# A change to a kernel

A Trainium2 kernel in raw Bass. Each change is traced through the code before it is run; then its result is given, and at the end why.

## The inputs

The reference program's inputs, by name, type and shape:

~~~text
x: float32 [4, 1024, 256]
ctx_1024: float32 [4, 154, 256]
mask_1x1xSxS2_bk0: bool [1, 1, 1024, 154]
L0_xattn_Wq: float32 [256, 256]
L0_xattn_Wk: float32 [256, 256]
L0_xattn_Wv: float32 [256, 256]
L0_xattn_Wo: float32 [256, 256]
L0_xattn_bo: float32 [256]
L0_ffn_weight: float32 [256, 256]
L0_ffn_bias: float32 [256]
~~~

## The kernel

This version passes the check below. Parts that the changes do not touch are left out, as marked.

~~~python
from contextlib import ExitStack
import concourse.bass as bass
from concourse import mybir
ALU = mybir.AluOpType
ACT = mybir.ActivationFunctionType
X = mybir.AxisListType.X
XY = mybir.AxisListType.XY
F32 = mybir.dt.float32
F16 = mybir.dt.float16
BF16 = mybir.dt.bfloat16
F8 = mybir.dt.float8e4
I32 = mybir.dt.int32
U8 = mybir.dt.uint8
RMAX = bass.bass_isa.ReduceOp.max
P = 128
H = 16
DK = 16
NP = H // 2
G = H // 4
T = 4
R = P * T
LW = 32
KR = 97 + H
KM = 97
NEG = -60000.0
EPS = 1e-5
RS = 64.0
SB = 2
MB = 3
ZX = 10
ZX_0 = 10
ZC = 14
LAG = 3
NU = T * NP
EARLY = 26
WITH = (1, 2, 3, 2, 1, 2, 1, 3, 1, 2, 3, 2, 5, 2, 2, 0, 0, 0, 0, 0)
WITH_0 = (0, 0, 2, 2, 2, 2, 2, 3, 2, 2, 3, 2, 5, 3, 2, 0, 0, 0, 0, 0)
MZ = 15
CH = 5
NC = G * CH
def units(with_z, z, part=0, parts=1):
    lo, n = sum(with_z[:z]), with_z[z]
    return range(lo + n * part // parts, lo + n * (part + 1) // parts)
def at(k, per, plus=0):
    return k[0] * (2 * per) + (k[1] * per + plus)
def ahead(k, d):
    n = k[1] + d
    return (k[0] + n // 2, n % 2)
def first(k, d=0):
    return isinstance(k[0], int) and 2 * k[0] + k[1] - d < 0
def xattn_ffn(nc, x, ctx, mask, wq, wk, wv, wo, bo, wf, bf, out):
    B, S, D = x.shape
    SK = ctx.shape[1]
    C = D // P
    L = SK - P
    KP = P + LW
    CT = SK // 2
    NB = B * S // R
    VB = H * LW + G * P
    ST = S // R
# ... lines 61 to 64 left out
    q_dram = nc.dram_tensor("q_dram", (2, 2, D, R), F16, kind="Internal").ap()
    k_dram = nc.dram_tensor("k_dram", (2, D, B * KP), F16, kind="Internal").ap()
    s_dram = nc.dram_tensor("s_dram", (H * R,), F32, kind="Internal").ap()
    r_dram = nc.dram_tensor("r_dram", (2, H * R), F16, kind="Internal").ap()
    with ExitStack() as stack:
        def sb(name, shape, dt):
            return stack.enter_context(nc.sbuf_tensor(name, shape, dt))
        def sem(name):
            return stack.enter_context(nc.semaphore(name))
# ... lines 74 to 110 left out
        m_t = sb("m_t", [H, R], F16)
        p_t = sb("p_t", [P, 2, CH, R], F32)
        o_t = sb("o_t", [P, 2, G, R], F32)
        sums = sb("sums", [P, R * H // P], F32)
# ... lines 115 to 133 left out
        NW = C * D
# ... lines 135 to 146 left out
        ps = stack.enter_context(nc.psum_tensor("ps", [P, 8, 512], F32))
        SC, OB, MX, GP = 0, SB, SB + 1, SB + 1 + MB
# ... lines 149 to 207 left out
        exp_done = sem("exp_done")
        pv_done = sem("pv_done")
        ot_out = sem("ot_out")
# ... lines 211 to 237 left out
        LAST = (B - 1, 1)
        block = stack.enter_context(nc.Block())
        @block.sync
        def _(sp):
            def load_x_a(k):
                if not first(k, 2):
                    sp.wait_ge(xn_ready, at(k, 1, -1))
                sp.sem_inc(past_sp, 1)
                sp.dma_start(x_a[:, k[1]], x_rows[bass.ds(at(k, 1), 1)].rearrange("s p t c -> p (s t) c")
                             ).then_inc(x_a_in[k[1]], 16)
            def send_q(k):
                sp.wait_ge(qhi_out, at(k, C, C))
                sp.wait_ge(qlo_out, at(k, C, C))
                for n, part in enumerate((q_hi, q_lo)):
                    sp.dma_start(q_dram[k[1], n].rearrange("(c p) r -> p c r", p=P), part[:]).then_inc(q_sent, 16)
            def stack_q(k, half):
                sp.wait_ge(q_sent, at(k, 32, 32))
                if not first(k, 2):
                    sp.sem_inc(past_sp, 1)
                    sp.wait_ge(sc_done, at(k, NC, (half - 3) * NC // 2))
                for n, part in enumerate((0, 0, 1)):
                    sp.dma_start(q_st[32 * n:32 * n + 32, k[1], 4 * half:4 * half + 4],
                                 q_dram[k[1], part].rearrange("(p d) r -> d p r", d=32)[:, 4 * half:4 * half + 4]
                                 ).then_inc(q_stacked[k[1]][half], 16)
            def stack_m(k):
                sp.wait_ge(mt_out, at(k, 1, 1))
                sp.dma_start(q_st[KM:KR, k[1]], m_t[:, None, :].to_broadcast([H, NP, R])).then_inc(m_stacked[k[1]], 16)
            def outputs(k, g):
                sp.wait_ge(ot_out, at(k, G, g + 1))
                if g == 0 and not first(k, 2):
                    sp.sem_inc(past_sp, 1)
                    sp.wait_ge(at_ready, at(k, C, -C))
                sp.dma_start(a_raw[64 * (g % 2):64 * (g % 2) + 64, k[1], g // 2], o_t[0:P:2, k[1], g]
                             ).then_inc(a_in[k[1]], 16)
            def gather_sums(k):
                sp.wait_ge(ot_out, at(k, G, G))
                sp.dma_start(s_dram.rearrange("(g i r) -> i g r", i=4, r=R), o_t[1:P:32, k[1]]
                             ).then_inc(sums_sent, 16)
                sp.wait_ge(sums_sent, at(k, 16, 16))
                if not first(k, 1):
                    sp.sem_inc(past_sp, 1)
                    sp.wait_ge(recip, at(k, 1))
                sp.dma_start(sums[:, :], s_dram.rearrange("(p w) -> p w", p=P)).then_inc(sums_in, 16)
            def send_reciprocals(k):
                sp.wait_ge(rs_split, at(k, 2, 2))
                sp.dma_start(r_dram.rearrange("i (p w) -> p i w", p=P), rs_16[:]).then_inc(rs_sent, 16)
                sp.wait_ge(rs_sent, at(k, 16, 16))
                if not first(k, 1):
                    sp.sem_inc(past_sp, 1)
                    sp.wait_ge(rs_spread, at(k, C))
                sp.dma_start(rs_row[:, :], r_dram.rearrange("i (h r) -> (i h) r", r=R)).then_inc(rsrow_in, 16)
            def keys_of(b):
                return k_all[:].rearrange("r p s b k -> r (p s) (b k)")[:, :, bass.ds(b * KP, KP)]
            def half_of(keys, half):
                return keys[:, NP * half:NP * half + NP]
            def k_max_for(b, half):
                sp.dma_start(half_of(k_max[:].rearrange("r p s k -> r (p s) k"), half), half_of(keys_of(b), half)
                             ).then_inc(kmax_in[half], 16)
            def k_now_for(b, half):
                sp.dma_start(half_of(k_now[:].rearrange("r p s k -> r (p s) k"), half), half_of(keys_of(b), half)
                             ).then_inc(know_in[half], 16)
            def v_now_for(b, half):
                W = VB // 4
                sp.dma_start(v_now[:].rearrange("p (m n) -> p m n", m=2)[:, :, W * half:W * half + W],
                             v_all[:].rearrange("p b (m n) -> p (b m) n", m=2)[:, bass.ds(b * 2, 2),
                                                                              W * half:W * half + W]
                             ).then_inc(vnow_in[half], 16)
# ... lines 305 to 365 left out
            def step(k, more=2, back=True):
                j, n, a = ahead(k, -1), ahead(k, 1), ahead(k, 2)
                if more > 1 and not first(k, 2):
                    load_x_a(a)
                if more > 0 and not first(k, 1):
                    stack_q(n, 1)
                if back and k[1] == 0:
                    sp.wait_ge(sc_done, at(k, NC))
                    sp.sem_inc(past_sp, 1)
                    k_now_for(k[0], 1)
                if back:
                    outputs(j, 3)
                    gather_sums(j)
                if back and k[1] == 0:
                    sp.wait_ge(pv_done, at(k, G))
                    sp.sem_inc(past_sp, 1)
                    v_now_for(k[0], 1)
                outputs(k, 0)
                if back:
                    send_reciprocals(j)
                if more > 1 and k[1] == 0:
                    sp.wait_ge(max_done, at(n, NU, NU // 2))
                    sp.sem_inc(past_sp, 1)
                    k_max_for(a[0], 0)
                if more > 0 and k[1] == 1:
                    sp.wait_ge(sc_done, at(k, NC, NC // 2))
                    sp.sem_inc(past_sp, 1)
                    k_now_for(n[0], 0)
                if more > 1:
                    send_q(a)
                outputs(k, 1)
                if more > 0 and k[1] == 1:
                    sp.wait_ge(pv_done, at(k, G, G // 2))
                    sp.sem_inc(past_sp, 1)
                    v_now_for(n[0], 0)
                if more > 0:
                    stack_m(n)
                if more > 1:
                    stack_q(a, 0)
                if more > 1 and k[1] == 0:
                    sp.wait_ge(max_done, at(n, NU, NU))
                    sp.sem_inc(past_sp, 1)
                    k_max_for(a[0], 1)
                outputs(k, 2)
# ... lines 410 to 451 left out
            def load_x_c(k):
                if not first(k, 2):
                    pool.wait_ge(xbo_ready, at(k, 1, -1))
                    pool.sem_inc(past_pool, 1)
                pool.dma_start(x_c[:, k[1]], x_rows[bass.ds(at(k, 1), 1)].rearrange("s p t c -> p (s t) c")
                               ).then_inc(x_c_in[k[1]], 16)
            def residual(k):
                pool.wait_ge(bias_in, 32)
                pool.wait_ge(x_c_in[k[1]], at((k[0], 0), 8, 16))
                if not first(k, 1):
                    pool.wait_ge(x1_ready, at(k, C))
                nc.gpsimd.tensor_tensor(x_bo[:], x_c[:, k[1]], bo_all[:, None, :].to_broadcast([P, T, D]),
                                        ALU.add).then_inc(xbo_ready, 1)
            def ln_c(k):
                pool.wait_ge(lnc_stats, at(k, 1, 1))
                if not first(k, 1):
                    pool.wait_ge(xq_ready, at(k, T))
                nc.gpsimd.tensor_tensor(rs_c[:, 0], ve_c[:, 0], half[:, :], ALU.pow).then_inc(lnc_pool, 1)
                pool.wait_ge(lnc_pool, at(k, 2, 1))
                nc.gpsimd.tensor_tensor(rs_c[:, 1], rs_c[:, 0], ve_c[:, 1], ALU.mult).then_inc(lnc_pool, 1)
            def add_bias(k):
                pool.wait_ge(x1_ready, at(k, C, C))
                if not first(k, 1):
                    pool.wait_ge(y_ready, at(k, 1, 1))
                nc.gpsimd.tensor_tensor(x1_bf[:], x1[:], bf_all[:, None, :].to_broadcast([P, T, D]), ALU.add
                                        ).then_inc(x1bf_ready, 1)
            def finish(k):
                pool.wait_ge(x1bf_ready, at(k, 1, 1))
                pool.wait_ge(ff_out, at(k, C, C))
                nc.gpsimd.tensor_tensor(y[:, k[1]], x1_bf[:], ff[:], ALU.add).then_inc(y_ready, 1)
                pool.wait_ge(y_ready, at(k, 1, 2))
                pool.sem_inc(past_pool, 1)
                pool.dma_start(out_rows[bass.ds(at(k, 1), 1)].rearrange("s p t c -> p (s t) c"), y[:, k[1]]
                               ).then_inc(stored[k[1]], 16)
# ... lines 486 to 506 left out
            def step(k, more=2, back=2):
                if more > 1:
                    ln_a(ahead(k, 2))
                load_x_c(k)
                if back > 1:
                    finish(ahead(k, -2))
                if back > 0:
                    residual(ahead(k, -1))
                    ln_c(ahead(k, -1))
                    add_bias(ahead(k, -1))
                if back > 1:
                    i = ahead(k, -2)
                    pool.wait_ge(stored[i[1]], at((i[0], 0), 8, 16))
# ... lines 520 to 533 left out
        def _(act):
# ... lines 535 to 539 left out
            def evacuate(n, dst, src):
                act.wait_ge(pro_pe, n)
                nc.scalar.activation(dst, src, ACT.Copy).then_inc(pro_act, 1)
            def weight_out(n, i, bank):
                evacuate(n, w_t[:, i].rearrange("p c n -> p (c n)"), ps[:, bank])
# ... lines 545 to 557 left out
            def x_transposed(k):
                for c in range(C):
                    act.wait_ge(xt_done, at(k, C, c + 1))
                    if not first(k, 1) and c == 0:
                        act.wait_ge(q_done, at(k, C))
                    nc.scalar.activation(xn_t[:, c], ps[:, GP + c], ACT.Copy).then_inc(xt_out, 1)
            def q_high(k, c):
                act.wait_ge(q_done, at(k, C, c + 1))
                if not first(k, 1) and c == 0:
                    act.wait_ge(q_sent, at(k, 32))
                nc.scalar.activation(q_hi[:, c], ps[:, GP + c], ACT.Copy).then_inc(qhi_out, 1)
            def max_transposed(k):
                act.wait_ge(mt_done, at(k, 1, 1))
                if not first(k, 1):
                    j = ahead(k, -1)
                    act.wait_ge(m_stacked[j[1]], at((j[0], 0), 8, 16))
                nc.scalar.activation(m_t[:, :], ps[0:H, MX + NU % MB], ACT.Copy).then_inc(mt_out, 1)
            def exps(k, n):
                g = n // CH
                if n % CH == 0 and (not first(k, 1) or g >= 2):
                    act.wait_ge(pv_done, at(k, G, g - 1))
                act.wait_ge(sc_done, at(k, NC, n + 1))
                nc.scalar.activation(p_t[:, g % 2, n % CH], ps[:, SC + n % SB], ACT.Exp, scale=DK ** -0.5
                                     ).then_inc(exp_done, 1)
            def heads_out(k, g):
                act.wait_ge(pv_done, at(k, G, g + 1))
                if g == 0 and not first(k, 2):
                    act.wait_ge(a_in[k[1]], at((k[0], 0), 8 * G))
                    act.wait_ge(sums_sent, at(k, 16, -16))
                nc.scalar.activation(o_t[:, k[1], g], ps[:, OB], ACT.Copy).then_inc(ot_out, 1)
            def quantised_transposed(k):
                for c in range(C):
                    act.wait_ge(xqt_done, at(k, C, c + 1))
                    nc.scalar.activation(xq_t[:, c], ps[:, GP + c], ACT.Copy).then_inc(xqt_out, 1)
            def layer_out(k):
                for u in range(C):
                    act.wait_ge(ff_done, at(k, C, u + 1))
                    if not first(k, 1) and u == 0:
                        act.wait_ge(y_ready, at(k, 1, 1))
                    nc.scalar.activation(ff[:, 2 * u:2 * u + 2].rearrange("p t c -> p (t c)"), ps[:, GP + u],
                                         ACT.Copy).then_inc(ff_out, 1)
            def quantise(k, t):
                if t == 0:
                    act.wait_ge(lnc_pool, at(k, 2, 2))
                    act.sem_inc(past_act, 1)
                nc.scalar.activation(xq[:, t], x1[:, t], ACT.Identity, bias=rs_c[:, 1, t:t + 1],
                                     scale=rs_c[:, 0, t:t + 1], saturate=False).then_inc(xq_ready, 1)
# ... lines 605 to 627 left out
            def step(k, more=2, back=2):
                i, j, n, a = ahead(k, -2), ahead(k, -1), ahead(k, 1), ahead(k, 2)
                zx = ZX if back > 1 else ZX_0
                for z in range(NC):
                    exps(k, z)
                    if z == 2 and back == 1 and first(k, 2):
                        act.wait_ge(wf_done, 1)
                        nc.scalar.activation(wf_t[:].rearrange("p c n -> p (c n)"), wf_ps, ACT.Copy
                                             ).then_inc(wf_out, 1)
                    if z == 1 and back == 0:
                        act.wait_ge(mhalf_stacked, 16)
                        max_transposed(k)
                    if z == 2 and back > 0:
                        heads_out(j, G - 1)
                    if z in (0, 1, 2, 3) and back > 1:
                        quantise(i, z)
                    if z == 5 and more > 0 and back > 1:
                        quantised_transposed(i)
                    if z == 7 and more > 0 and back > 1:
                        layer_out(i)
                    if z % CH == 2 and z > CH and more > 0:
                        heads_out(k, z // CH - 1)
                    if z == zx and more > 1:
                        x_transposed(a)
                    if z in (zx + 2, zx + 3) and more > 1:
                        q_high(a, z - zx - 2)
                    if z == MZ and more > 0:
                        max_transposed(n)
# ... lines 656 to 672 left out
        def _(dve):
            def row_stats(src, stats, done, t):
                nc.vector.bn_stats(stats[:, t], src[:, t]).then_inc(done, 1)
            def row_moments(k, stats, mv, done):
                for t in range(T):
                    dve.wait_ge(done, at(k, 2 * T, t + 1))
                    dve.sem_inc(past_dve, 1)
                    nc.vector.bn_aggr(mv[:, t], stats[:, t]).then_inc(done, 1)
                dve.wait_ge(done, at(k, 2 * T, 2 * T))
            def stats_a(k, t):
                if t == 0:
                    dve.wait_ge(x_a_in[k[1]], at((k[0], 0), 8, 16))
                row_stats(x_a[:, k[1]], st_a, lna_dve, t)
            def moments_a(k):
                row_moments(k, st_a, mv_a, lna_dve)
                if not first(k, 1):
                    dve.wait_ge(lna_pool, at(k, 3))
                nc.vector.tensor_scalar(ve_a[:, 0], mv_a[:, :, 1], EPS, None, ALU.add)
                nc.vector.tensor_scalar(ve_a[:, 1], mv_a[:, :, 0], -1.0, None, ALU.mult
                                        ).then_inc(lna_stats, 1)
            def q_low(k, c):
                dve.wait_ge(qhi_out, at(k, C, c + 1))
                if not first(k, 1) and c == 0:
                    dve.wait_ge(q_sent, at(k, 32))
                nc.vector.tensor_tensor(q_lo[:, c], ps[:, GP + c], q_hi[:, c], ALU.subtract
                                        ).then_inc(qlo_out, 1)
            def maxima(k, u):
                if u == 0 and not first(k, 1):
                    dve.wait_ge(mt_done, at(k, 1))
                p, t = u // T, u % T
                dve.wait_ge(max_done, at(k, NU, u + 1))
                nc.vector.tensor_reduce(m_neg[:, t, 2 * p:2 * p + 2],
                                        ps[:, MX + u % MB, 0:2 * SK].rearrange("p (s k) -> p s k", s=2),
                                        X, ALU.max, negate=True).then_inc(max_red, 1)
            def reciprocals(k):
                dve.wait_ge(sums_in, at(k, 16, 16))
                nc.vector.reciprocal(rsum[:, :], sums[:, :]).then_inc(recip, 1)
                dve.wait_ge(recip, at(k, 1, 1))
                if not first(k, 1):
                    dve.wait_ge(rs_sent, at(k, 16))
                nc.vector.tensor_copy(rs_16[:, 0], rsum[:, :]).then_inc(rs_split, 1)
                dve.wait_ge(rs_split, at(k, 2, 1))
                nc.vector.tensor_tensor(rs_16[:, 1], rsum[:, :], rs_16[:, 0], ALU.subtract).then_inc(rs_split, 1)
            def normalise(k):
                dve.wait_ge(a_in[k[1]], at((k[0], 0), 8 * G, 16 * G))
                if not first(k, 1):
                    dve.wait_ge(wo_done, at(k, C))
                for c in range(C):
                    dve.wait_ge(rs_spread, at(k, C, c + 1))
                    nc.vector.tensor_tensor(a_t[:, c], ps[:, GP + c], a_raw[:, k[1], c], ALU.mult
                                            ).then_inc(at_ready, 1)
            def add_residual(k, u):
                dve.wait_ge(xbo_ready, at(k, 1, 1))
                dve.wait_ge(wo_done, at(k, C, u + 1))
                if u == 0 and not first(k, 1):
                    dve.wait_ge(x1bf_ready, at(k, 1))
                nc.vector.tensor_tensor(x1[:, 2 * u:2 * u + 2].rearrange("p t c -> p (t c)"), ps[:, GP + u],
                                        x_bo[:, 2 * u:2 * u + 2].rearrange("p t c -> p (t c)"), ALU.add
                                        ).then_inc(x1_ready, 1)
            def stats_c(k, t):
                if t % 2 == 0:
                    dve.wait_ge(x1_ready, at(k, C, t // 2 + 1))
                    dve.sem_inc(past_dve, 1)
                row_stats(x1, st_c, lnc_dve, t)
            def moments_c(k):
                row_moments(k, st_c, mv_c, lnc_dve)
                if not first(k, 1):
                    dve.wait_ge(lnc_pool, at(k, 2))
                nc.vector.tensor_scalar(ve_c[:, 0], mv_c[:, :, 1], EPS, None, ALU.add)
                nc.vector.tensor_scalar(ve_c[:, 1], mv_c[:, :, 0], -1.0, None, ALU.mult
                                        ).then_inc(lnc_stats, 1)
# ... lines 744 to 807 left out
            def step(k, more=2, back=2):
                j, n, a = ahead(k, -1), ahead(k, 1), ahead(k, 2)
                zx = ZX if back > 1 else ZX_0
                for z in range(NC):
                    if z == 0 and not back:
                        for u in range(EARLY, NU):
                            maxima(k, u)
                    for u in units(WITH if back > 1 else WITH_0, z) if more > 0 else ():
                        maxima(n, u)
                    zs = zx - 8 if back > 1 else 0
                    if zs <= z < zs + T and more > 1:
                        stats_a(a, z - zs)
                        if z == zs + T - 1:
                            moments_a(a)
                    if z == 8 and back:
                        reciprocals(j)
                    if z in (zx + 2, zx + 3) and more > 1:
                        q_low(a, z - zx - 2)
                    if z == ZC and back and more > 0:
                        normalise(j)
                    if z in (ZC + 1, ZC + 2) and back and more > 0:
                        u = z - ZC - 1
                        add_residual(j, u)
                        for t in (2 * u, 2 * u + 1):
                            stats_c(j, t)
                    if z == ZC + 3 and back and more > 0:
                        moments_c(j)
# ... lines 835 to 840 left out
            def heads_out(g):
                dve.wait_ge(pv_done, G * (NB - 1) + g + 1)
                if g == 0:
                    dve.wait_ge(a_in[1], 16 * G * (B - 1))
                    dve.wait_ge(sums_sent, 16 * (NB - 2))
                nc.vector.tensor_copy(o_t[:, 1, g], ps[:, OB]).then_inc(ot_out, 1)
# ... lines 847 to 870 left out
            dve.wait_ge(lnc_pool, 2 * NB)
            dve.wait_ge(xqt_done, C * (NB - 1))
            for t in range(T // 2, T):
                nc.vector.tensor_scalar(xq[:, t], x1[:, t], rs_c[:, 0, t:t + 1], rs_c[:, 1, t:t + 1], ALU.mult, ALU.add,
                                        saturate=False).then_inc(xq_ready, 1)
            dve.wait_ge(x1bf_ready, NB)
            for u in range(C):
                dve.wait_ge(ff_out, C * (NB - 1) + u + 1)
                nc.vector.tensor_tensor(y[:, 1, 2 * u:2 * u + 2], x1_bf[:, 2 * u:2 * u + 2], ff[:, 2 * u:2 * u + 2],
                                        ALU.add).then_inc(y_last, 1)
        @block.tensor
        def _(pe):
            pe.wait_ge(pool_const, 3)
            def transpose_weight(i, bank):
                pe.wait_ge(w_in[i], 16)
                for c in range(C):
                    for o in range(C):
                        last = nc.tensor.transpose(ps[:, bank, c * D + o * P:c * D + o * P + P],
                                                   w_raw[:, i, o, c * P:c * P + P], ident[:, :])
                last.then_inc(pro_pe, 1)
            pe.wait_ge(ctx_in_s, 16)
            for n in range(4):
                c, s = n // 2, n % 2
                for t in range(4):
                    last = nc.tensor.transpose(ps[:, 1 + n, t * CT:(t + 1) * CT],
                                               ctx_in[:, 4 * s + t, c * P:c * P + P], ident[0:CT, 0:CT])
                last.then_inc(pro_pe, 1)
            transpose_weight(1, 0)
            transpose_weight(0, 5)
            def transpose_x(k):
                pe.wait_ge(xn_ready, at(k, 1, 1))
                if not first(k, 4):
                    pe.wait_ge(ff_out, at(k, C, -3 * C))
                elif not first(k, 3):
                    pe.wait_ge(wf_out, 1)
                elif not first(k, 1):
                    pe.wait_ge(qlo_out, at(k, C))
                for c in range(C):
                    for t in range(T):
                        last = nc.tensor.transpose(ps[:, GP + c, t * P:t * P + P],
                                                   xn[:, t, c * P:c * P + P], ident[:, :])
                    last.then_inc(xt_done, 1)
            def project_q(k, c, parts=(0, 1)):
                if c == 0 and 0 in parts:
                    pe.wait_ge(xt_out, at(k, C, C))
                if c == 0 and first(k, 1):
                    pe.wait_ge(pro_act, 6)
                for i in parts:
                    last = nc.tensor.matmul(ps[:, GP + c], w_t[:, 0, i, c * P:c * P + P], xn_t[:, i],
                                            start=i == 0, stop=i == C - 1)
                if C - 1 in parts:
                    last.then_inc(q_done, 1)
            def transpose_m(k):
                pe.wait_ge(max_red, at(k, T * NP, T * NP))
                for t in range(T):
                    last = nc.tensor.transpose(ps[0:H, MX + NU % MB, t * P:t * P + P], m_neg[:, t], ident[:, :])
                last.then_inc(mt_done, 1)
            def write_out(own):
                def row_scores(k, u):
                    p, t = u // T, u % T
                    if u % (NU // 2) == 0:
                        half = u // (NU // 2)
                        pe.wait_ge(q_stacked[k[1]][half], at((k[0], 0), 24, 48))
                        if first(k, 1):
                            pe.wait_ge(q_ones, 32)
                            pe.wait_ge(ones_sent, 16 * (1 + B))
                            pe.wait_ge(kmax_built, 16 * 7)
                        elif not first(k, 2):
                            pe.wait_ge(kmax_in[half], at((k[0], 0), 8))
                    if not first(k, 1) and u == NU % MB:
                        pe.wait_ge(mt_out, at(k, 1))
                    elif not first(k, 1) and u < MB:
                        pe.wait_ge(max_red, at(k, NU, u - 1))
                    elif u >= MB:
                        pe.wait_ge(max_red, at(k, NU, u - MB + 1))
                    dst = ps[:, MX + u % MB, 0:2 * SK]
                    last = nc.tensor.matmul(dst, q_st[0:KM, k[1], p, t * P:t * P + P],
                                            k_max[0:KM, p, :, 0:SK], start=True, stop=not own)
                    if own:
                        last = nc.tensor.matmul(
                            dst, ident16[:, :],
                            mask_own[:, T * k[1] + t, None, 0:SK].to_broadcast([P, 2, SK]),
                            start=False, stop=True)
                    last.then_inc(max_done, 1)
                def scores(k, n):
                    g, c = n // CH, n % CH
                    if n == 0 and first(k, 1):
                        pe.wait_ge(v_built, 2 + 4)
                    if n == 0 and first(k, 1):
                        pe.wait_ge(mhalf_stacked, 16)
                    if n == (NC // 2 if first(k, 1) else 0):
                        pe.wait_ge(m_stacked[k[1]], at((k[0], 0), 8, 16))
                    if n % (NC // 2) == 0:
                        pe.wait_ge(know_in[n // (NC // 2)], at((k[0], 0), 8, 16))
                    if not first(k, 1) or n >= SB:
                        pe.wait_ge(exp_done, at(k, NC, n - SB + 1))
                    bank = ps[:, SC + n % SB]
                    heads = [(c, 0, P, bank)] if c < 4 else [
                        (j, P, KP, ps[32 * j:32 * j + LW, SC + n % SB]) for j in range(4)]
                    for j, lo, hi, dst in heads:
                        last = nc.tensor.matmul(dst, k_now[:, 2 * g + j // 2, j % 2, lo:hi],
                                                q_st[:, k[1], 2 * g + j // 2], start=True, stop=not own)
                        if own:
                            for t in range(T):
                                last = nc.tensor.matmul(dst[:, t * P:t * P + P],
                                                        mask_own[:, T * k[1] + t, lo:hi], ident16[:, :],
                                                        start=False, stop=t == T - 1)
                    last.then_inc(sc_done, 1)
                def values(k, n):
                    g, c = n // CH, n % CH
                    if c == 0:
                        if not first(k, 1) or g > 0:
                            pe.wait_ge(ot_out, at(k, G, g))
                        if g % 2 == 0:
                            pe.wait_ge(vnow_in[g // 2], at((k[0], 0), 8, 16))
                    pe.wait_ge(exp_done, at(k, NC, n + 1))
                    if c < 4:
                        h = 4 * g + c
                        nc.tensor.matmul(ps[32 * c:32 * c + LW, OB], v_now[:, h * LW:(h + 1) * LW],
                                         p_t[:, g % 2, c], start=True, stop=False)
                    else:
                        nc.tensor.matmul(ps[:, OB], v_now[:, H * LW + g * P:H * LW + (g + 1) * P],
                                         p_t[:, g % 2, c], start=False, stop=True).then_inc(pv_done, 1)
                def spread_reciprocals(k, emptied, count):
                    if first(k, 1):
                        pe.wait_ge(spread_made, 1)
                    pe.wait_ge(rsrow_in, at(k, 16, 16))
                    pe.wait_ge(emptied, count)
                    for c in range(C):
                        nc.tensor.matmul(ps[:, GP + c], spread[:, c], rs_row[:, :], start=True, stop=True
                                         ).then_inc(rs_spread, 1)
                def output(k, u):
                    if u == 0:
                        pe.wait_ge(at_ready, at(k, C, C))
                    for t in (2 * u, 2 * u + 1):
                        for c in range(C):
                            last = nc.tensor.matmul(ps[:, GP + u, (t % 2) * D:(t % 2 + 1) * D],
                                                    a_t[:, c, t * P:t * P + P], w_t[:, 3, c, :],
                                                    start=c == 0, stop=c == C - 1)
                    last.then_inc(wo_done, 1)
                def transpose_xq(k):
                    pe.wait_ge(xq_ready, at(k, T, T))
                    pe.sem_inc(past_pe, 1)
                    for c in range(C):
                        for t in range(T):
                            last = nc.tensor.matmul(ps[:, GP + c, t * P:t * P + P], xq[:, t, c * P:c * P + P],
                                                    ident8[:, :], start=True, stop=True)
                        last.then_inc(xqt_done, 1)
                def layer(k):
                    pe.wait_ge(xqt_out, at(k, C, C))
                    for u in range(C):
                        for t in (2 * u, 2 * u + 1):
                            for c in range(C):
                                last = nc.tensor.matmul(ps[:, GP + u, (t % 2) * D:(t % 2 + 1) * D],
                                                        xq_t[:, c, t * P:t * P + P], wf_t[:, c, :],
                                                        start=c == 0, stop=c == C - 1)
                        last.then_inc(ff_done, 1)
                def step(k, more=2, back=2):
                    i, j, n, a = ahead(k, -2), ahead(k, -1), ahead(k, 1), ahead(k, 2)
                    zx = ZX if back > 1 else ZX_0
                    for z in range(NC):
                        scores(k, z)
                        if z == 0 and back == 0:
                            for u in range(EARLY, NU):
                                row_scores(k, u)
                        if z == 1 and back == 0:
                            transpose_m(k)
                        def search(part):
                            for u in units(WITH if back > 1 else WITH_0, z, part, 3) if more > 0 else ():
                                row_scores(n, u)
                        search(0)
                        if z == 5 and back > 1:
                            transpose_xq(i)
                        if z == 7 and back > 1:
                            layer(i)
                        if z == zx and more > 1:
                            transpose_x(a)
                        if z in (zx + 2, zx + 3) and more > 1:
                            project_q(a, z - zx - 2, (0,))
                        search(1)
                        if z in (zx + 2, zx + 3) and more > 1:
                            project_q(a, z - zx - 2, (1,))
                        search(2)
                        if more > 0 and z == MZ:
                            transpose_m(n)
                        if z == ZC and back > 0 and more > 0:
                            if more > 1:
                                spread_reciprocals(j, qlo_out, at(a, C, C))
                            else:
                                spread_reciprocals(j, ff_out, at(j, C))
                        if z in (ZC + 1, ZC + 2) and back > 0 and more > 0:
                            output(j, z - ZC - 1)
                        if z == 2 and back == 1 and first(k, 2):
                            pe.wait_ge(wf_dve, 7)
                            pe.wait_ge(qlo_out, at(n, C, C))
                            for c in range(C):
                                for o in range(C):
                                    last = nc.tensor.transpose(wf_ps[:, c * D + o * P:c * D + o * P + P],
                                                               wf_q[:, o, c * P:c * P + P], identb[:, :])
                            last.then_inc(wf_done, 1)
                        for v in {LAG % CH: (), (LAG + 1) % CH: (z - LAG - 1, z - LAG)}.get(z % CH, (z - LAG,)):
                            if v >= 0:
                                values(k, v)
                            elif back > 0:
                                values(j, NC + v)
                for c in range(C):
                    project_q((0, 1), c)
                    for u in range(8 * c, 8 * c + 8):
                        row_scores((0, 0), u)
                pe.wait_ge(max_red, NU // 2)
                pe.wait_ge(v_built, 2 + 4)
                for t in range(T):
                    last = nc.tensor.transpose(ps[0:H // 2, SC, t * P:t * P + P], m_neg[:, t, 0:H // 2], ident[:, :])
                last.then_inc(mhalf_done, 1)
                for u in range(8 * C, EARLY):
                    row_scores((0, 0), u)
                step((0, 0), back=0)
                step((0, 1), back=1)
                with pe.Fori(1, B - 1) as h:
                    step((h, 0))
                    step((h, 1))
                step((B - 1, 0), more=1)
                step(LAST, more=0)
                for z in range(NC - LAG, NC):
                    values(LAST, z)
                for k, emptied, count in ((ahead(LAST, -1), ff_out, C * (NB - 2)), (LAST, x1_ready, C * (NB - 1))):
                    spread_reciprocals(k, emptied, count)
                    for u in range(C):
                        output(k, u)
                pe.wait_ge(x1_ready, C * NB)
                for k in (ahead(LAST, -1), LAST):
                    if k == LAST:
                        pe.wait_ge(ff_out, C * (NB - 1))
                    transpose_xq(k)
                    layer(k)
            pe.wait_ge(pro_act, 5)
            for n in range(2 * C):
                c, s = n // 2, n % 2
                for i in range(C):
                    last = nc.tensor.matmul(ps[:, n, 0:2 * SK], w_t[:, 1, i, c * P:c * P + P],
                                            ctx_t[:, i, s * 2 * SK:(s + 1) * 2 * SK], start=i == 0, stop=i == C - 1)
                last.then_inc(kt_done, 1)
            transpose_x((0, 0))
            transpose_weight(2, 4)
            pe.wait_ge(pro_act, 6)
            transpose_weight(3, 5)
            for c in range(C):
                project_q((0, 0), c)
            pe.wait_ge(pro_act, 7)
            pe.wait_ge(klo_out, 3)
            for b in range(B):
                for i in range(C):
                    last = nc.tensor.matmul(ps[:, b // 2, (b % 2) * D:(b % 2 + 1) * D],
                                            ctx_t[:, i, b * SK:b * SK + P], w_t[:, 2, i, :],
                                            start=i == 0, stop=i == C - 1)
            last.then_inc(v_done, 1)
            for b in range(B):
                for j in range(4):
                    for i in range(C):
                        wv_j = w_t[:, 2, i, :].rearrange("p (g j d) -> p g j d", g=G, j=4)[:, :, j]
                        last = nc.tensor.matmul(ps[32 * j:32 * j + L, 2, b * G * DK:(b + 1) * G * DK],
                                                ctx_t[:, i, b * SK + P:(b + 1) * SK], wv_j,
                                                start=i == 0, stop=i == C - 1)
            last.then_inc(v_done, 1)
            transpose_x((0, 1))
            pe.wait_ge(dve_const, 3)
            pe.wait_ge(pro_act, 8)
            pe.wait_ge(klo_out, 4)
            pe.wait_ge(mask_dve, 7)
            differs = nc.tensor.value_load(own_flag[0:1, 0:1])
            with pe.If(differs > 0):
                write_out(True)
            with pe.Else():
                write_out(False)
_OUT = ((4, 1024, 256), "float32")
_INS = ["x", "ctx_1024", "mask_1x1xSxS2_bk0", "L0_xattn_Wq", "L0_xattn_Wk", "L0_xattn_Wv", "L0_xattn_Wo",
        "L0_xattn_bo", "L0_ffn_weight", "L0_ffn_bias"]
def kernel(**inputs):
    import numpy as _np
    import concourse.bacc as _bacc
    from concourse import mybir as _mybir
    from concourse.bass_utils import run_bass_kernel_spmd as _run
    nc = _bacc.Bacc("TRN2", target_bir_lowering=False, num_devices=1)
    arrays, args = {}, []
    for name in _INS:
        a = _np.ascontiguousarray(inputs[name])
        arrays[f"in_{name}_dram"] = a
        args.append(nc.dram_tensor(f"in_{name}_dram", a.shape, _mybir.dt.from_np(a.dtype), kind="ExternalInput").ap())
    dt = _mybir.dt.from_np(_np.dtype(_OUT[1]))
    args.append(nc.dram_tensor("out_dram", _OUT[0], dt, kind="ExternalOutput").ap())
    xattn_ffn(nc, *args)
    r = _run(nc, [arrays], core_ids=[0])
    return r.results[0]["out_dram"]
~~~

## The check

Each version is built for the chip and then run in the instruction-level simulator with its race detector on. The run must end, and the outputs must be finite and agree with the reference within bounds. A version can fail by a data race, a semaphore race, a deadlock, NaN or inf, wrong values, a read of memory that it has not written, or a refusal by the build. The simulator fills memory that was never written with NaN and refuses most reads of bytes that still belong to an earlier tile. The race detector takes semaphore waits and drains, with what follows from them, as order. Queue order serves between TensorE's matmuls and transposes, except in the row-tile case below; on another engine it does not order a compute instruction's write after an earlier compute instruction's read, whatever the distance. It also counts as data races, when nothing orders them, two engines on one PSUM bank and 32-partition quadrant, reads included; two matmuls from different row tiles of one tiling mode into one bank and quadrant; and two Pool instructions in which different Q7 cores both read or both write the same 16 partitions, the cores being counted from each operand's start partition. A wait on an engine's compute instruction covers its earlier compute instructions. Most reads of SBUF or PSUM bytes last written under another tensor's name are refused, padding included.

## Change 1, to the kernel above

~~~diff
--- before.py
+++ after.py
@@ -1068,7 +1068,7 @@
                                     last = nc.tensor.transpose(wf_ps[:, c * D + o * P:c * D + o * P + P],
                                                                wf_q[:, o, c * P:c * P + P], identb[:, :])
                             last.then_inc(wf_done, 1)
-                        for v in {LAG % CH: (), (LAG + 1) % CH: (z - LAG - 1, z - LAG)}.get(z % CH, (z - LAG,)):
+                        for v in ((z - LAG - 2, z - LAG - 1, z - LAG), (z - LAG,), (z - LAG,), (), ())[z % CH]:
                             if v >= 0:
                                 values(k, v)
                             elif back > 0:
@@ -1091,7 +1091,7 @@
                     step((h, 1))
                 step((B - 1, 0), more=1)
                 step(LAST, more=0)
-                for z in range(NC - LAG, NC):
+                for z in range(NC - CH, NC):
                     values(LAST, z)
                 for k, emptied, count in ((ahead(LAST, -1), ff_out, C * (NB - 2)), (LAST, x1_ready, C * (NB - 1))):
                     spread_reciprocals(k, emptied, count)
~~~

### Trace

1. Hunk one alters which `values` calls PE makes after each z in `step`. It touches p_t slots g%2, bank OB, v_now, and waits and increments on ot_out, vnow_in, exp_done and pv_done. Hunk two alters the tail, from `range(NC - LAG, NC)` to `range(NC - CH, NC)`, so LAST's trailing calls become 15..19 instead of 17..19.

2. Call lists, with NC=20, CH=5, LAG=3.
 Before: z=0,1,2 gave -3,-2,-1; z=3 none; z=4 gave 0,1; z=5,6,7 gave 2,3,4; z=9 gave 5,6; and so on to z=19 with 15,16.
 After: z=0 gives -5,-4,-3; z=1 -2; z=2 -1; z=3,4 none; z=5 0,1,2; z=6 3; z=7 4; z=10 5,6,7; z=11 8; z=12 9; z=15 10,11,12; z=16 13; z=17 14; z=18,19 none.
 A negative v becomes `values(j, NC + v)`, that is 15..19. Each index occurs once, ascending. In step (0,0), back=0, so negatives are dropped. LAST has no successor, and hunk two supplies exactly 15..19.

3. Group ends: value 4 stays at z=7, 9 at z=12, 14 at z=17, and 19 at z=2 of the next step. So every pv_done increment keeps its z; only the first two values of each group move one z later.

4. Do the moved indices evaluate correctly? For k=(h,0), `ahead(k,-1)` is (h-1,1). values(j,15) has g=3, c=0 and waits `ot_out` at 8(h-1)+4+3, the count of heads_out(j,2). For k=(0,1), j=(0,0) and the count is 3. For LAST=(3,1) the count is 31. g%2=1 means no vnow_in wait at 15; group 2 has already waited vnow_in[1].

5. Can PE and ACT block each other? `exps(k,n)` at n%5==0 waits `at(k, G, g - 1)`.
 exps(k,0) needs group 2 of j, whose value 14 is at z=17 of j. exps(k,5) needs group 3 of j, value 19, at PE z=2 of k; scores(k,2) needs exps(k,0) only. exps(k,10) needs group 0 of k, finished at PE z=7 after scores(k,7), which needs exps(k,5). exps(k,15) needs group 1, at z=12, after scores(k,12), which needs exps(k,10). Each is reached with no cycle.

6. What of heads_out? ACT does heads_out(j,3) after exps(k,2), needing value 19. PE has issued it after scores(k,2), values(j,15..18) before it needing only exps of j and ot_out 3 of j, which ACT gives at z=17 of j. heads_out(k,0) follows exps(k,7) and needs value 4 at PE z=7. values(k,5) at z=10 then waits ot_out g=1. In LAST, DVE's `heads_out` does the copying; its call sites are left out, but the pv_done positions it waits on move only in what precedes them. On DVE, reciprocals(j) itself needs heads_out(j,3), not LAST's values.

7. Does work now ahead of the deferred values depend on them? At z=0, scores(k,0) needs m_stacked[k], know_in[0] and exps of j through 18. SP's stack_m for k runs in step j after outputs(j,1), group 1. row_scores(n,u) needs q_stacked[n][0], issued before outputs(j,2). Neither needs values(j,15) or (16). At z=5, transpose_xq(i) needs xq_ready from ACT z=0..3, which sits behind heads_out(j,3), whose value 19 is at z=2. At z=15, transpose_m needs 32 maxima; WITH sums to 32 by z=14 and DVE's normalise(j) needs the spread at PE z=14. Those do not depend on values(k,10).

8. Overwrites of p_t: slot 1 holds j's group 3 while exps(k,0..4) write slot 0. exps(k,5), the first to rewrite slot 1, waits pv_done 4·idx(k), all of j. Slot 0 is guarded likewise at n=10.

9. Overwrites of v_now: half 1 is reloaded behind `sp.wait_ge(pv_done, at(k, G))`, every value of j, so the deferred 15 and 16 are included. Half 0 is reloaded behind groups 0 and 1 of k. An increment on value 5g+4 covers earlier PE instructions, as PE matmuls complete in program order, as the Trainium skill's TensorE page states.

10. Bank OB: group g+1's c=0 waits ot_out for group g before its start=True matmul, so neither PE/ACT overlap nor a clear of live bits appears. All five matmuls contract over 128 rows, so no differing row tiles.

11. Is transitive order lost by moving waits? The old z=19 wait on ot_out (heads_out(j,2), after exps(j,17)) is replaced by scores(k,0)'s wait on exps(j,18), later on ACT. The old z=4 wait on heads_out(j,3) is covered by scores(k,5)'s wait on exps(k,3). Between the old place and these waits PE issues nothing else. The vnow_in waits concern only v_now.

12. Weighing: no new increment arises, and increment order on pv_done stays. The riskiest access is values(j,15..16) reading p_t slot 1 and v_now during the next step; `act.wait_ge(pv_done, at(k, G, g - 1))` and SP's pv_done wait close it. The forecast is a pass.

Verdict before the run: it passes the check (chance of passing: 93 in 100).

### Result

The version passed the check.

## Why change 1 passed

A near version failed with a data race:

~~~text
PsumBankConflict: PSUM bank conflict (core 0): DVE READ(ps) and the earlier PE WRITE(ps) both use PSUM bank 2, partitions 64-95, and nothing orders them: the earlier instruction is PE instruction #1040 and engine DVE is only synchronized with PE instructions through #1034.
Prior Instruction I-6886 :  PE Matmult wait:S[exp_done]>=158 out=[dt.float32@ps_set+263168:[[4096, 32], [1, 512]]] in=[dt.float32@p_t_set+3584:[[5120, 128], [1, 512]], dt.float32@v_now_set+448:[[1024, 128], [1, 32]]] start_tensor_calc=True stop_tensor_calc=False tile_size=(128, 32) tile_position=(0, 64) 
[cut]
~~~

From that version to this one:

~~~diff
--- before.py
+++ after.py
@@ -1092,5 +1092,5 @@
                 step((B - 1, 0), more=1)
                 step(LAST, more=0)
-                for z in range(NC - LAG, NC):
+                for z in range(NC - CH, NC):
                     values(LAST, z)
                 for k, emptied, count in ((ahead(LAST, -1), ff_out, C * (NB - 2)), (LAST, x1_ready, C * (NB - 1))):
~~~

The easiest place to break was the tail. With the new tuple, z=18 and z=19 issue nothing, so LAST's own step ends at `values(LAST, 14)`. The values 15 to 19 exist only through `for z in range(NC - CH, NC)`. That range includes 15, the c=0 call, which carries `pe.wait_ge(ot_out, at(k, G, g))`, here 4·7+3 = 31, before bank OB = 2 is rewritten.

The near version kept `range(NC - LAG, NC)`, 17 to 19, so 15 and 16 were never issued and neither was that wait. Its message fits: `exp_done>=158` is 7·20+18, value 17; p_t offset 3584 is 2560+2·512, group 3, c=2; v_now offset 448 is head 14; `tile_position=(0, 64)` is c=2. With `write_out(False)`, one matmul for score 18 and four for score 19 separate #1034, likely value 14, from #1040. The DVE read is likely `heads_out(2)`, released by pv_done 31.

The rule comes from the message, the check and the Trainium skill's PSUM page: two engines on one bank and quadrant need an order. In the passing version value 15's wait supplies it; PE program order then covers 16 to 19.

On a chip. No chip run of this version is shown, and a pass in the simulator leaves that open.

The trace in hindsight. The forecast was right. Step 2 decided it, by listing the calls and finding that hunk two supplies exactly 15 to 19; step 10 named the ot_out wait that the near version lost.

Recounted: WITH reaches 32 at z=14; LAST's wait is 31; scores(k,0) waits for exps(j,18) and scores(k,5) for exps(k,3).

Step 6 rested partly on left-out lines: the call sites of DVE's `heads_out`. The pass settles, for the simulator, its doubt about a block there and step 11's about lost transitive order.

To carry over. When a software-pipelined schedule defers more calls past the end of a step, list the indices that the last step issues and check that the drain loop begins at the next one, especially where the first call of a group alone carries the wait that frees the PSUM bank.
